# A change to a kernel

A Trainium2 kernel in raw Bass for eight cores. Each change is traced through the code before it is run; then its result is given, and at the end why.

## The inputs

From the reference program:

~~~python
kernel_name = 'mk_seq_preln_d1_jaxref_2048_3bf881'
def setup_inputs(seed: int = 0):
    np.random.seed(seed)
    _w = jnp.asarray
    def _L0_attn_setup():
        import jax, jax.numpy as jnp
        import numpy as np
        HIDDEN = 2048
        NUM_HEADS = 16
        HEAD_DIM = HIDDEN // NUM_HEADS
        RANK = 64
        BATCH = 1
        SEQ = 2048
        key = jax.random.key(seed)
        k1, k2, k3, k4, k5 = jax.random.split(key, 5)
        s_in = 0.02
        return {'hidden_states': jax.random.normal(k1, (BATCH, SEQ, HIDDEN), jnp.float32), 'Wq': jax.random.normal(k2, (RANK, HIDDEN), jnp.float32) * s_in, 'Wk': jax.random.normal(k3, (RANK, HIDDEN), jnp.float32) * s_in, 'Wv': jax.random.normal(k4, (HIDDEN, HIDDEN), jnp.float32) * s_in, 'Wo': jax.random.normal(k5, (HIDDEN, HIDDEN), jnp.float32) * s_in}
    _L0_attn_in = _L0_attn_setup()
    def _L0_ffn_setup():
        import jax, jax.numpy as jnp
        import numpy as np
        B, S, D, H = (4, 2048, 2048, 8192)
        def fwht(x):
            orig_shape = x.shape
            n = orig_shape[-1]
            x = x.reshape(-1, n)
            h = 1
            while h < n:
                xb = x.reshape(-1, n // (2 * h), 2, h)
                a = xb[:, :, 0, :]
                b = xb[:, :, 1, :]
                x = jnp.stack([a + b, a - b], axis=2).reshape(-1, n)
                h *= 2
            scale = jnp.asarray(1.0 / np.sqrt(n), dtype=x.dtype)
            return (x * scale).reshape(orig_shape)
        key = jax.random.key(seed)
        kx, k1, k2, k3 = jax.random.split(key, 4)
        x = jax.random.normal(kx, (B, S, D), dtype=jnp.float32)
        W1 = jax.random.normal(k1, (H, D), dtype=jnp.float32) * (1.0 / np.sqrt(D))
        W2 = jax.random.normal(k2, (D, H), dtype=jnp.float32) * (1.0 / np.sqrt(H))
        W3 = jax.random.normal(k3, (H, D), dtype=jnp.float32) * (1.0 / np.sqrt(D))
        return {'x': x, 'W1': W1, 'W2': W2, 'W3': W3}
    _L0_ffn_in = _L0_ffn_setup()
    _d = {
        "L0_attn_hidden_states": _L0_attn_in["hidden_states"],
        "L0_attn_Wq": _L0_attn_in["Wq"],
        "L0_attn_Wk": _L0_attn_in["Wk"],
        "L0_attn_Wv": _L0_attn_in["Wv"],
        "L0_attn_Wo": _L0_attn_in["Wo"],
        "L0_ffn_W1": _L0_ffn_in["W1"],
        "L0_ffn_W2": _L0_ffn_in["W2"],
        "L0_ffn_W3": _L0_ffn_in["W3"],
    }
    _x0 = _d["L0_attn_hidden_states"]
    _d["L0_attn_hidden_states"] = jax.random.normal(jax.random.fold_in(jax.random.key(seed), 1), (2, 4096, 2048), dtype=_x0.dtype)
    del _x0
    return _d
~~~

## The kernel

This version passes the check below. Parts that the changes do not touch are left out, as marked.

~~~python
import numpy as np
import ml_dtypes
import concourse.bass as bass
import concourse.mybir as mybir
from concourse.bass_utils import run_bass_kernel_spmd
from contextlib import ExitStack
F32 = mybir.dt.float32
BF16 = mybir.dt.bfloat16
U8 = mybir.dt.uint8
AF = mybir.ActivationFunctionType
ALU = mybir.AluOpType
AX = mybir.AxisListType.X
D = 2048
S = 4096
HD = 8192
NJ = S // 128
NG = NJ // 4
OWN = 1024
NI = OWN // 128
NA = HD // 128
EPS = 1e-5
FWHT_SCALE = 1.0 / float(np.sqrt(HD))
KB = 1024
TAIL = NA - 4
UNITS = ([(a + da, tt) for a in range(0, TAIL, 2) for tt in range(2) for da in range(2)]
         + [(a, tt) for tt in range(2) for a in range(TAIL, NA)])
UNIT_OF = {at: u for u, at in enumerate(UNITS)}
def build_program():
    nc = bass.Bass("TRN2", target_bir_lowering=False)
    xT = nc.dram_tensor("xT", [NJ, 128, D], F32, kind="ExternalInput").ap()
    wqkH = nc.dram_tensor("wqkH", [128, 16 * 128], F32, kind="ExternalInput").ap()
    wvH = nc.dram_tensor("wvH", [16, 128, 16 * 128], F32, kind="ExternalInput").ap()
    woH = nc.dram_tensor("woH", [4, 128, 4 * D], F32, kind="ExternalInput").ap()
    w1H = nc.dram_tensor("w1H", [NA, 128, 16 * 128], F32, kind="ExternalInput").ap()
    w3H = nc.dram_tensor("w3H", [NA, 128, 16 * 128], F32, kind="ExternalInput").ap()
    w2H = nc.dram_tensor("w2H", [64, 128, 4 * 512], F32, kind="ExternalInput").ap()
    h64p_in = nc.dram_tensor("h64p", [128, 128], BF16, kind="ExternalInput").ap()
    idt_in = nc.dram_tensor("idt", [128, 128], BF16, kind="ExternalInput").ap()
    out = nc.dram_tensor("out", [OWN, D], F32, kind="ExternalOutput").ap()
    x2_dram = nc.dram_tensor("x2_scratch", [OWN, D], F32, kind="Internal").ap()
    es = ExitStack()
    with es:
        def sb(name, shape, dtype):
            return es.enter_context(nc.sbuf_tensor(name, shape, dtype))
        def sem(name):
            return es.enter_context(nc.semaphore(name))
        def sems(name, n):
            return [sem(f"{name}{i}") for i in range(n)]
        idt = sb("idt_t", [128, 128], BF16)
        h64p = sb("h64p_t", [128, 128], BF16)
        onesf = sb("onesf", [128, 1], F32)
        eps_t = sb("eps_t", [128, 1], F32)
        bn = [sb(f"bn{i}", [128, 4, 6], F32) for i in range(2)]
        mv = sb("mv", [128, NJ, 2], F32)
        lnv = sb("lnv", [128, NJ], F32)
        rstd = sb("rstd", [128, NJ], F32)
        mx = sb("mx", [128, 8, NG + 1], F32)
        m_bf = sb("m_bf", [128, 8], BF16)
        linv = sb("linv", [128, 8], F32)
        pacc = sb("pacc", [128, 512], F32)
        lo_f = [pacc[:, :], sb("lo1", [128, 512], F32)[:, :]]
        ar = sb("arena", [128, 202 * KB], U8)
        R0, R1, R2, R3 = 0, 128 * KB, 160 * KB, 192 * KB
        def carve(off, dtype, *shape):
            nb = int(np.prod(shape)) * mybir.dt.size(dtype)
            ap = ar[:, off:off + nb].bitcast(dtype)
            if len(shape) == 2:
                ap = ap.rearrange("p (c t) -> p c t", c=shape[0], t=shape[1])
            if len(shape) == 3:
                ap = ap.rearrange("p (b c t) -> p b c t", b=shape[0], c=shape[1], t=shape[2])
            return ap
        y_tok = carve(R0, BF16, 4, NJ, 512)
        wo_sb = carve(R0, BF16, 16, D)
        u_sb = carve(R0 + 64 * KB, BF16, 16, OWN)
        y2n = [carve(R0 + (96 + 4 * i) * KB, BF16, 16, 128) for i in range(2)]
        xb = [carve(R0 + (104 + 8 * i) * KB, F32, 4, 512) for i in range(3)]
        hp = carve(R0, BF16, 64, OWN)
        pt = carve(R1, BF16, NJ, 512)
        wqk = carve(R1, BF16, 16, 128)
        wqk_f = carve(R1 + 4 * KB, F32, 16, 128)
        avg = carve(R1 + 12 * KB, F32, 128)
        kt = [carve(R1 + 13 * KB + KB * i, BF16, 4, 128) for i in range(2)]
        y2 = carve(R1, BF16, 16, OWN)
        yT = [carve(R2 + 16 * KB * i, BF16, 16, 512) for i in range(2)]
        z_sb = carve(R2, BF16, 16, OWN)
        w1_sb = [carve(R2 + 8 * KB * i, BF16, 16, 128) for i in range(4)]
        w3_sb = [carve(R2 + 8 * KB * i + 4 * KB, BF16, 16, 128) for i in range(4)]
        w2_sb = [carve(R2 + 4 * KB * i if i < 8 else R1 + 4 * KB * (i - 8), BF16, 4, 512)
                 for i in range(16)]
        kf = carve(R3, BF16, S)
        qf = carve(R3 + 8 * KB, BF16, OWN)
        wv_sb = [carve(R3, BF16, 16, 128), carve(R3 + 4 * KB, BF16, 16, 128),
                 carve(R0 + 96 * KB, BF16, 16, 128), carve(R0 + 100 * KB, BF16, 16, 128)]
        wv_early = [carve(R0 + 88 * KB, BF16, 16, 128), carve(R0 + 92 * KB, BF16, 16, 128)]
        sg = [carve(R3 + KB * i, BF16, 512) for i in range(6)]
        h1s = [carve(R3 + 6 * KB + 2 * KB * i, BF16, OWN) for i in range(2)]
        x3 = [carve(R3 + 2 * KB * i, F32, 512) for i in range(4)]
        pair = [es.enter_context(nc.psum_tensor(f"pp{i}", [128, 1024], F32)) for i in range(4)]
        bank = [pair[i // 2][:, (i % 2) * 512:(i % 2 + 1) * 512] for i in range(8)]
        bank_t = [b.bitcast(BF16).rearrange("p (c t) -> p c t", c=8, t=128) for b in bank]
        bank_bf = [b.bitcast(BF16) for b in bank]
        s_cst = sem("s_cst")
        s_idt = sem("s_idt")
        s_wqk = sem("s_wqk")
        s_wm = sem("s_wm")
        s_wc = sem("s_wc")
        s_x = sems("s_xld", NJ)
        s_bn = sem("s_bn")
        s_mv = sem("s_mv")
        s_rs = sem("s_rs")
        s_nmD = sem("s_nmD")
        s_T = sem("s_T")
        s_Te = sem("s_Te")
        s_K = sem("s_K")
        s_ks = sem("s_ks")
        s_kT = sem("s_kT")
        s_kf = sem("s_kf")
        s_S = sem("s_S")
        s_rm = sem("s_rm")
        s_mb = sem("s_mb")
        s_tr = sem("s_tr")
        s_aug = sem("s_aug")
        s_ST = sem("s_ST")
        s_exp = sem("s_exp")
        s_ay = sem("s_ay")
        s_z = sem("s_z")
        s_lred = sem("s_lred")
        s_l = sem("s_l")
        s_linv = sem("s_linv")
        s_wv = sems("s_wv", 4)
        s_v = sem("s_v")
        s_u = sem("s_u")
        s_wo = sems("s_wo", 4)
        s_wom = sem("s_wom")
        s_xb = sems("s_xb", 3)
# ... lines 136 to 153 left out
        s_h64 = sem("s_h64")
        s_h2e = sem("s_h2e")
        s_h2d = sem("s_h2d")
        s_w2 = sems("s_w2_", 16)
        s_w2m = sem("s_w2m")
        s_dn = sem("s_dn")
        s_x2l = sems("s_x2l", 4)
        s_x3 = sem("s_x3")
        s_out = sems("s_out", 4)
        N_CST = 4
        LAST = (NG - 1) * 512
        M1 = NJ + 4
        def wv_buf(i):
            return wv_early[i - 2] if i in (2, 3) else wv_sb[i % 4]
        def burst_base(i):
            return 4 if i < 18 else 0
        def kf_count(g):
            return g + 1 + min(g + 1, 2)
        def pool_program(e):
            def load_x(jc):
                e.dma_start(out=y_tok[:, :, jc, :],
                            in_=xT[jc, :, :].rearrange("p (b t) -> p b t", b=4, t=512)).then_inc(s_x[jc], 16)
            for jc in range(NJ):
                load_x(jc)
            def load_wv(i):
                e.dma_start(out=wv_buf(i).rearrange("p c q -> p (c q)"),
                            in_=wvH[i, :, :]).then_inc(s_wv[i % 4], 16)
            def load_wo(q):
                e.dma_start(out=wo_sb[:, 4 * q:4 * q + 4, :].rearrange("p c o -> p (c o)"),
                            in_=woH[q, :, :]).then_inc(s_wo[q], 16)
            e.wait_ge(s_ST, 32)
            load_wv(0)
            load_wv(1)
            e.wait_ge(s_ay, 20)
            load_wo(0)
            load_wo(1)
            e.wait_ge(s_ay, 24)
            load_wo(2)
            load_wo(3)
            e.wait_ge(s_ay, 28)
            load_wv(2)
            load_wv(3)
            for i in range(4, 16):
                if i == 6:
                    e.wait_ge(s_ay, 32)
                e.wait_ge(s_v, i - 3)
                load_wv(i)
            for a in range(NA):
                if a == 0:
                    e.wait_ge(s_v, 16)
                if a >= 4:
                    e.wait_ge(s_g, UNIT_OF[a - 4, 1] + 1)
                e.dma_start(out=w1_sb[a % 4].rearrange("p c q -> p (c q)"),
                            in_=w1H[a, :, :]).then_inc(s_w1[a % 4], 16)
                if a >= 4:
                    e.wait_ge(s_lm, UNIT_OF[a - 4, 1] + 1)
                e.dma_start(out=w3_sb[a % 4].rearrange("p c q -> p (c q)"),
                            in_=w3H[a, :, :]).then_inc(s_w3[a % 4], 16)
            for q in range(64):
                if q < 8:
                    if q % 2 == 0:
                        e.wait_ge(s_g, UNIT_OF[60 + q // 2, 1] + 1)
                    else:
                        e.wait_ge(s_lm, UNIT_OF[60 + q // 2, 1] + 1)
                elif q < 16:
                    e.wait_ge(s_lm, 128)
                else:
                    ob, bq = divmod(q, 16)
                    e.wait_ge(s_w2m, (2 * ob - 1) * 16 + bq + 1)
                e.dma_start(out=w2_sb[q % 16].rearrange("p c o -> p (c o)"),
                            in_=w2H[q, :, :]).then_inc(s_w2[q % 16], 16)
        def sp_program(e):
            e.dma_start(out=wqk_f.rearrange("p c q -> p (c q)"), in_=wqkH[:, :]).then_inc(s_wqk, 16)
            e.dma_start(out=idt[:, :], in_=idt_in[:, :]).then_inc(s_idt, 16)
            e.dma_start(out=h64p[:, :], in_=h64p_in[:, :]).then_inc(s_idt, 16)
            def load_xb(ic):
                e.dma_start(out=xb[ic % 3].rearrange("p b t -> p (b t)"),
                            in_=xT[ic, :, :]).then_inc(s_xb[ic % 3], 16)
            e.wait_ge(s_ay, 32)
            for ic in range(3):
                load_xb(ic)
            for ic in range(NI):
                e.wait_ge(s_x2, 4 * ic + 4)
                e.dma_start(out=x2_dram[ic * 128:(ic + 1) * 128, :],
                            in_=xb[ic % 3].rearrange("p b t -> p (b t)")).then_inc(s_xst[ic % 3], 16)
                e.wait_ge(s_y2n, ic + 1)
                if ic >= 1:
                    e.wait_ge(s_y2t, 16 * ic)
                e.dma_start_transpose(out=y2[:, :, ic * 128:(ic + 1) * 128],
                                      in_=y2n[ic % 2].rearrange("p c t -> p (c t)")).then_inc(s_y2t, 16)
                if ic + 3 < NI:
                    e.wait_ge(s_xst[ic % 3], 16 * (ic // 3 + 1))
                    load_xb(ic + 3)
            e.wait_ge(s_xst[0], 48)
            e.wait_ge(s_xst[1], 48)
            e.wait_ge(s_xst[2], 32)
            e.wait_ge(s_wom, 32)
            e.wait_ge(s_y2t, 16 * NI)
            for m in range(30):
                e.wait_ge(s_h1e, 4 * m + 4)
                for da in range(2):
                    for s in range(2):
                        row = s * 64 + 2 * m + da
                        e.dma_start(out=hp[row:row + 1, :, :],
                                    in_=h1s[s][da * 64:(da + 1) * 64, :]).then_inc(s_sc, 16)
            for tt in range(2):
                e.wait_ge(s_h1e, 4 * (30 + tt) + 4)
                for j in range(2):
                    for da in range(2):
                        row = TAIL + 2 * j + da
                        e.dma_start(out=hp[row:row + 1, :, tt * 512:(tt + 1) * 512],
                                    in_=h1s[0][da * 64:(da + 1) * 64, j * 512:(j + 1) * 512]
                                    ).then_inc(s_sct[tt], 16)
            e.wait_ge(s_sc, 64 * 30)
            for tt in range(2):
                e.wait_ge(s_sct[tt], 128)
            e.wait_ge(s_h, 256)
            for n in range(32):
                p, tc = divmod(n, 4)
                ob, tg = divmod(p, 2)
                tch = tg * 4 + tc
                if n >= 4:
                    e.wait_ge(s_out[n % 4], 16 * (n // 4))
                e.dma_start(out=x3[n % 4],
                            in_=x2_dram[tch * 128:(tch + 1) * 128,
                                        ob * 512:(ob + 1) * 512]).then_inc(s_x2l[n % 4], 16)
            for k in range(4):
                e.wait_ge(s_out[k], 16 * 8)
        def act_program(e):
            def rs(b):
                two = slice(2 * b, 2 * b + 2)
                e.wait_ge(s_mv, 2 * b + 2)
                e.activation(lnv[:, two], mv[:, two, 1], AF.Ln, bias=eps_t[:, :]).then_inc(s_rs, 1)
                e.wait_ge(s_rs, 2 * b + 1)
                e.activation(rstd[:, two], lnv[:, two], AF.Exp, scale=-0.5).then_inc(s_rs, 1)
            def t_evict(jc):
                g, j4 = divmod(jc, 4)
                if g >= 2 and j4 == 0:
                    e.wait_ge(s_K, 4 * (g - 1))
                for h in range(2):
                    n = 2 * jc + h
                    e.wait_ge(s_T, n + 1)
                    e.copy(yT[g % 2][:, 8 * h:8 * h + 8, j4 * 128:(j4 + 1) * 128],
                           bank_t[n % 4]).then_inc(s_Te, 1)
            def k_scale(jc):
                g, j4 = divmod(jc, 4)
                w = 128 if g < 2 else 64
                e.wait_ge(s_rs, 2 * (jc // 2) + 2)
                e.wait_ge(s_K, 2 * (jc // 2) + 2)
                if g >= 2 and j4 == 0:
                    e.wait_ge(s_kT, g - 1)
                e.activation(kt[g % 2][:, j4, 0:w], bank[4][:, j4 * 128:j4 * 128 + w], AF.Identity,
                             scale=rstd[:, jc:jc + 1]).then_inc(s_ks, 1)
            def kf_evict(g):
                e.wait_ge(s_kT, g + 1)
                cols = slice(g * 512, (g + 1) * 512)
                if g < 2:
                    e.copy(qf[0:64, cols], bank_bf[5][0:64, 0:512]).then_inc(s_kf, 1)
                    e.copy(kf[0:64, cols], bank_bf[5][64:128, 0:512]).then_inc(s_kf, 1)
                else:
                    e.copy(kf[0:64, cols], bank_bf[5][0:64, 0:512]).then_inc(s_kf, 1)
            def kf_evict_pair(h):
                e.wait_ge(s_kT, NG + h)
                e.copy(kf[0:64, LAST + 256 * h:LAST + 256 * (h + 1)],
                       bank_bf[5][0:64, 256 * h:256 * (h + 1)]).then_inc(s_kf, 1)
            e.wait_ge(s_cst, N_CST)
            for slot in range(1, NJ):
                t_evict(slot - 1)
                if slot % 2 == 0:
                    rs((slot - 2) // 2)
                if slot % 2 == 1 and slot >= 3:
                    k_scale(slot - 3)
                    k_scale(slot - 2)
                if slot % 4 == 3 and slot >= 7:
                    kf_evict((slot - 7) // 4)
            t_evict(NJ - 1)
            kf_evict_pair(0)
            rs(NJ // 2 - 1)
            k_scale(NJ - 2)
            k_scale(NJ - 1)
            kf_evict_pair(1)
            for hf in range(2):
                if hf == 1:
                    e.wait_ge(s_ay, 16)
                    e.wait_ge(s_lred, 8)
                for jp in range(16):
                    e.wait_ge(s_ST, 16 * hf + jp + 1)
                    e.activation(pt[:, 2 * jp:2 * jp + 2, :], pair[jp % 2][:, :],
                                 AF.Exp).then_inc(s_exp, 1)
                for dc in range(16):
                    e.wait_ge(s_ay, 16 * hf + dc + 1)
                    b = 4 + dc if dc < 4 else dc % 4
                    e.copy(z_sb[:, dc, hf * 512:(hf + 1) * 512], bank[b]).then_inc(s_z, 1)
            for i in range(16):
                e.wait_ge(s_v, i + 1)
                e.copy(u_sb[:, i, :], pair[i % 4][:, :]).then_inc(s_u, 1)
            def rs2(ic):
                e.wait_ge(s_mv2, ic + 1)
                e.activation(lnv[:, ic:ic + 1], mv[:, ic, 1:2], AF.Ln, bias=eps_t[:, :]).then_inc(s_rs2, 1)
                e.wait_ge(s_rs2, 2 * ic + 1)
                e.activation(rstd[:, ic:ic + 1], lnv[:, ic:ic + 1], AF.Exp, scale=-0.5).then_inc(s_rs2, 1)
            for ic in range(NI):
                rs2(ic)
            def silu(u):
                e.wait_ge(s_g, u + 1)
                if u >= 6:
                    e.wait_ge(s_h, 8 * ((u - 6) // 4 + 1))
                e.activation(sg[u % 6], bank[u % 2], AF.Silu).then_inc(s_silu, 1)
            def scatter_upper(tt):
                e.wait_ge(s_h1e, 4 * (30 + tt) + 4)
                for j in range(2):
                    for da in range(2):
                        row = 64 + TAIL + 2 * j + da
                        e.dma_start(out=hp[row:row + 1, :, tt * 512:(tt + 1) * 512],
                                    in_=h1s[1][da * 64:(da + 1) * 64, j * 512:(j + 1) * 512]
                                    ).then_inc(s_sct[tt], 16)
            def lo_copy(m):
                e.wait_ge(s_h, 8 * m + 8)
                if m >= 1:
                    e.wait_ge(s_h1e, 4 * m)
                for j in range(2):
                    e.copy(lo_f[j], bank[4 + 2 * j]).then_inc(s_lo, 1)
# ... lines 376 to 382 left out
            def h2_evict(i):
                for j in range(2):
                    t = 2 * i + j
                    cols = slice((i // 16) * 512, (i // 16) * 512 + 512)
                    k = t % 32
                    e.wait_ge(s_h64, 4 * t + 4)
                    e.activation(hp[:, 2 * k, cols], bank[burst_base(i) + 2 * j], AF.Copy,
                                 scale=FWHT_SCALE).then_inc(s_h2e, 1)
            for i in range(4):
                h2_evict(i)
# ... lines 393 to 404 left out
                            in_=x3[n % 4]).then_inc(s_out[n % 4], 16)
        def dve_program(e):
            e.memset(onesf[:, :], 1.0).then_inc(s_cst, 1)
            e.memset(eps_t[:, :], EPS).then_inc(s_cst, 1)
            e.memset(avg, 1.0 / D).then_inc(s_cst, 1)
            e.memset(kf[64:65, :], 1.0).then_inc(s_cst, 1)
            def center():
                e.wait_ge(s_wm, 1)
                e.tensor_tensor(wqk, wqk_f, bank[7][:, 0:128].unsqueeze(1).broadcast_to([128, 16, 128]),
                                ALU.subtract).then_inc(s_wc, 1)
            def stats(jc):
                e.wait_ge(s_x[jc], 16)
                for b in range(4):
                    e.bn_stats(bn[jc % 2][:, b, :], y_tok[:, b, jc, :]).then_inc(s_bn, 1)
                e.wait_ge(s_bn, 4 * jc + 4)
                e.bn_aggr(mv[:, jc, :], bn[jc % 2][:, :, :]).then_inc(s_mv, 1)
            def norm(jc):
                e.wait_ge(s_rs, 2 * (jc // 2) + 2)
                e.wait_ge(s_T, 2 * jc + 2)
                yv = y_tok[:, :, jc, :]
                e.tensor_scalar(yv, yv, mv[:, jc, 0:1], rstd[:, jc:jc + 1],
                                ALU.subtract, ALU.mult).then_inc(s_nmD, 1)
            def row_max(n, ic, g, b):
                e.wait_ge(s_S, n + 1)
                e.reduce_max(mx[:, ic, g:g + 1], bank[b], axis=AX).then_inc(s_rm, 1)
            def row_max_pair(h):
                for k in range(2):
                    e.wait_ge(s_S, NJ - 4 + 4 * h + 2 * k + 2)
                    e.reduce_max(mx[:, 2 * k:2 * k + 2, NG - 1 + h:NG + h],
                                 bank[2 * h + k].rearrange("p (i t) -> p i t", i=2, t=256),
                                 axis=AX).then_inc(s_rm, 2)
            def max_row(hf, b):
                e.wait_ge(s_rm, M1 + 32 * hf)
                e.reduce_max(m_bf[:, 4 * hf:4 * hf + 4], mx[:, 4 * hf:4 * hf + 4, 0:NG + 1 - hf],
                             axis=AX).then_inc(s_mb, 1)
                e.wait_ge(s_tr, hf + 1)
                e.tensor_scalar_mul(qf[64:65, hf * 512:(hf + 1) * 512], bank_bf[b][0:1, 0:512],
                                    -1.0).then_inc(s_aug, 1)
            def l_reduce(hf, k):
                e.wait_ge(s_exp, 16 * hf + 16)
                if hf == 1:
                    e.wait_ge(s_l, 1)
                e.reduce_sum(pacc[:, 64 * k:64 * k + 64],
                             pt[:, :, 64 * k:64 * k + 64].rearrange("p j i -> p i j"),
                             axis=AX).then_inc(s_lred, 1)
            def l_inverse(hf):
                e.wait_ge(s_l, hf + 1)
                e.reciprocal(linv[:, 4 * hf:4 * hf + 4], bank[4][:, 0:4]).then_inc(s_linv, 1)
            def row_max0(n):
                row_max(n, n % 4, n // 4, 6 + n % 2)
            for slot in range(NJ):
                stats(slot)
                if slot == 1:
                    center()
                if slot >= 8:
                    row_max0(slot - 8)
            row_max0(NJ - 8)
            row_max0(NJ - 7)
            norm(0)
            row_max0(NJ - 6)
            row_max0(NJ - 5)
            norm(1)
            row_max_pair(0)
            row_max_pair(1)
            max_row(0, 4)
            for jc in range(2, NJ):
                norm(jc)
            for k in range(8):
                for m in range(4 * k, 4 * k + 4):
                    row_max(M1 + m, 4 + m // 8, m % 8, 4 + m % 4)
                l_reduce(0, k)
            max_row(1, 5)
            l_inverse(0)
            for k in range(8):
                l_reduce(1, k)
            l_inverse(1)
            def norm2(ic):
                e.wait_ge(s_rs2, 2 * ic + 2)
                if ic >= 2:
                    e.wait_ge(s_y2t, 16 * (ic - 1))
                e.tensor_scalar(y2n[ic % 2].rearrange("p c t -> p (c t)"),
                                xb[ic % 3].rearrange("p b t -> p (b t)"),
                                mv[:, ic, 0:1], rstd[:, ic:ic + 1],
                                ALU.subtract, ALU.mult).then_inc(s_y2n, 1)
            e.wait_ge(s_v, 16)
            for ic in range(NI):
                e.wait_ge(s_xb[ic % 3], 16 * (ic // 3 + 1))
                for ob in range(4):
# ... lines 493 to 501 left out
                    e.wait_ge(s_x2, n + 1)
                    e.bn_stats(bn[ic % 2][:, ob, :], xv).then_inc(s_bn2, 1)
                e.wait_ge(s_bn2, 4 * ic + 4)
                e.bn_aggr(mv[:, ic, :], bn[ic % 2][:, :, :]).then_inc(s_mv2, 1)
            norm2(NI - 1)
            def combine(m):
                e.wait_ge(s_h, 8 * m + 8)
                if 1 <= m <= 30:
                    e.wait_ge(s_sc, 64 * m)
                if m == 31:
                    e.wait_ge(s_sct[0], 128)
                for j in range(2):
                    cols = slice(j * 512, (j + 1) * 512)
                    bank_b = bank[4 + 2 * j + 1]
                    e.wait_ge(s_lo, 2 * m + j + 1)
                    e.tensor_tensor(h1s[0][:, cols], lo_f[j], bank_b, ALU.add).then_inc(s_h1e, 1)
                    e.tensor_tensor(h1s[1][:, cols], lo_f[j], bank_b, ALU.subtract).then_inc(s_h1e, 1)
# ... lines 519 to 524 left out
            def h2_evict(i):
                for j in range(2):
                    t = 2 * i + j
                    cols = slice((i // 16) * 512, (i // 16) * 512 + 512)
                    k = t % 32
                    e.wait_ge(s_h64, 4 * t + 4)
                    e.tensor_scalar_mul(hp[:, 2 * k + 1, cols], bank[burst_base(i) + 2 * j + 1],
                                        FWHT_SCALE).then_inc(s_h2d, 1)
            def residual(n):
                p, tc = divmod(n, 4)
                e.wait_ge(s_dn, n + 1)
                e.wait_ge(s_x2l[n % 4], 16 * (n // 4 + 1))
                e.tensor_tensor(x3[n % 4], x3[n % 4], bank[4 * (p % 2) + tc], ALU.add).then_inc(s_x3, 1)
            for i in range(4):
                h2_evict(i)
            combine(31)
            for i in range(4, 18):
                h2_evict(i)
            for n in range(4):
                residual(n)
            for i in range(18, 32):
                h2_evict(i)
            for n in range(4, 32):
                residual(n)
        def pe_program(e):
            def y_cols(jc, dc):
                return y_tok[:, dc // 4, jc, (dc % 4) * 128:(dc % 4 + 1) * 128]
            def transposes(jc):
                e.wait_ge(s_x[jc], 16)
                for h in range(2):
                    n = 2 * jc + h
                    if n >= 4:
                        e.wait_ge(s_Te, n - 3)
                    for c in range(8):
                        mm = e.transpose(bank_t[n % 4][:, c, :], y_cols(jc, 8 * h + c), idt[:, :])
                    mm.then_inc(s_T, 1)
            def center_mean():
                e.wait_ge(s_wqk, 16)
                e.wait_ge(s_cst, N_CST)
                for c in range(16):
                    mm = e.matmul(bank[7][:, 0:128], avg, wqk_f[:, c, :], start=(c == 0), stop=(c == 15))
                mm.then_inc(s_wm, 1)
            def k_tok(jc):
                g, j4 = divmod(jc, 4)
                w = 128 if g < 2 else 64
                if jc == 0:
                    e.wait_ge(s_wc, 1)
                e.wait_ge(s_Te, 2 * jc + 2)
                if jc >= 2 and jc % 2 == 0:
                    e.wait_ge(s_ks, jc)
                for c in range(16):
                    mm = e.matmul(bank[4][:, j4 * 128:j4 * 128 + w],
                                  yT[g % 2][:, c, j4 * 128:(j4 + 1) * 128], wqk[:, c, 128 - w:128],
                                  start=(c == 0), stop=(c == 15))
                mm.then_inc(s_K, 1)
            def k_transpose(g):
                w = 128 if g < 2 else 64
                e.wait_ge(s_ks, 4 * g + 4)
                if g >= 1:
                    e.wait_ge(s_kf, kf_count(g - 1))
                for j4 in range(4):
                    mm = e.transpose(bank_bf[5][0:w, j4 * 128:(j4 + 1) * 128], kt[g % 2][:, j4, 0:w], idt[:, :])
                mm.then_inc(s_kT, 1)
            def score(n, ii, j, b):
                e.matmul(bank[b], qf[0:64, ii * 128:(ii + 1) * 128], kf[0:64, j * 512:(j + 1) * 512],
                         start=True, stop=True).then_inc(s_S, 1)
            def score0(g, ic):
                n = 4 * g + ic
                if ic == 0:
                    e.wait_ge(s_kf, kf_count(g))
                if n >= 2:
                    e.wait_ge(s_rm, n - 1)
                score(n, ic, g, 6 + n % 2)
            def max_transpose(hf, b):
                e.wait_ge(s_mb, hf + 1)
                for ic in range(4):
                    mm = e.transpose(bank_bf[b][0:1, ic * 128:(ic + 1) * 128],
                                     m_bf[:, 4 * hf + ic:4 * hf + ic + 1], idt[:, :])
                mm.then_inc(s_tr, 1)
            def scores_t(hf, jp):
                if jp >= 2:
                    e.wait_ge(s_exp, 16 * hf + jp - 1)
                for h in range(2):
                    jc = 2 * jp + h
                    mm = e.matmul(bank[2 * (jp % 2) + h], kf[0:65, jc * 128:(jc + 1) * 128],
                                  qf[0:65, hf * 512:(hf + 1) * 512], start=True, stop=True)
                mm.then_inc(s_ST, 1)
            def l_matmul(hf):
                e.wait_ge(s_lred, 8 * hf + 8)
                for ic in range(4):
                    mm = e.matmul(bank[4][:, ic:ic + 1], pacc[:, ic * 128:(ic + 1) * 128], onesf[:, :],
                                  start=True, stop=True)
                mm.then_inc(s_l, 1)
            e.wait_ge(s_idt, 32)
            def k_transpose_pair(h):
                e.wait_ge(s_ks, NJ - 2 + 2 * h)
                e.wait_ge(s_kf, kf_count(NG - 2) + h)
                for j4 in (2 * h, 2 * h + 1):
                    mm = e.transpose(bank_bf[5][0:64, j4 * 128:(j4 + 1) * 128], kt[(NG - 1) % 2][:, j4, 0:64],
                                     idt[:, :])
                mm.then_inc(s_kT, 1)
            def score0_pair(h):
                e.wait_ge(s_kf, kf_count(NG - 2) + 1 + h)
                e.wait_ge(s_Te, 2 * NJ)
                for ic in range(4):
                    e.matmul(bank[2 * h + ic // 2][:, (ic % 2) * 256:(ic % 2 + 1) * 256],
                             qf[0:64, ic * 128:(ic + 1) * 128],
                             kf[0:64, LAST + 256 * h:LAST + 256 * (h + 1)],
                             start=True, stop=True).then_inc(s_S, 1)
            for slot in range(NJ):
                if slot == 1:
                    center_mean()
                if slot >= 2:
                    k_tok(slot - 2)
                if slot % 4 == 2 and slot >= 6:
                    k_transpose((slot - 6) // 4)
                if slot >= 8:
                    score0(*divmod(slot - 8, 4))
                transposes(slot)
            k_tok(NJ - 2)
            k_transpose_pair(0)
            score0(NG - 2, 0)
            score0(NG - 2, 1)
            k_tok(NJ - 1)
            score0(NG - 2, 2)
            score0(NG - 2, 3)
            score0_pair(0)
            k_transpose_pair(1)
            score0_pair(1)
            max_transpose(0, 4)
            for hf in range(2):
                e.wait_ge(s_aug, hf + 1)
                e.wait_ge(s_rm, M1 + 32 * hf)
                if hf == 0:
                    e.wait_ge(s_Te, 64)
                else:
                    e.wait_ge(s_z, 14)
                scores_t(hf, 0)
# ... lines 663 to 666 left out
                for jp in range(16):
                    e.wait_ge(s_exp, 16 * hf + jp + 1)
                    for jc in (2 * jp, 2 * jp + 1):
                        if hf == 0:
                            e.wait_ge(s_nmD, jc + 1)
                        for dc in range(4):
                            mm = e.matmul(bank[4 + dc], y_cols(jc, dc), pt[:, jc, :],
                                          start=(jc == 0), stop=(jc == NJ - 1))
                            if jc == NJ - 1:
                                mm.then_inc(s_ay, 1)
                    if jp + 2 < 16:
                        scores_t(hf, jp + 2)
                for dc in range(4, 16):
                    if dc >= 8:
                        e.wait_ge(s_z, 16 * hf + dc - 3)
                    for jc in range(NJ):
                        mm = e.matmul(bank[dc % 4], y_cols(jc, dc), pt[:, jc, :],
                                      start=(jc == 0), stop=(jc == NJ - 1))
                    mm.then_inc(s_ay, 1)
                    if hf == 0 and dc < 12:
                        for m in range(4 * (dc - 4), 4 * (dc - 4) + 4):
                            if m < 4:
                                e.wait_ge(s_z, m + 1)
                            else:
                                e.wait_ge(s_rm, M1 + m - 3)
                            score(M1 + m, 4 + m // 8, m % 8, 4 + m % 4)
                    if hf == 0 and dc == 13:
                        e.wait_ge(s_rm, M1 + 32)
                        max_transpose(1, 5)
                    if dc == 13:
                        e.wait_ge(s_z, 16 * hf + 4)
                        l_matmul(hf)
            for i in range(16):
# ... lines 700 to 704 left out
                for c in range(16):
# ... lines 706 to 709 left out
                    for hf in range(2):
                        mm = e.matmul(bank[2 * (i % 4) + hf], wv_buf(i)[:, c, :],
                                      z_sb[:, c, hf * 512:(hf + 1) * 512],
                                      start=(c == 0), stop=(c == 15))
                mm.then_inc(s_v, 1)
            for ic in range(NI):
                for ob in range(4):
                    n = 4 * ic + ob
                    if n >= 6:
                        e.wait_ge(s_x2, n - 5)
                    for c in range(16):
                        if n == 0:
                            if c % 4 == 0:
                                e.wait_ge(s_wo[c // 4], 16)
                            e.wait_ge(s_u, max(c + 1, 13))
                        mm = e.matmul(bank[n % 6], u_sb[:, c, ic * 128:(ic + 1) * 128],
                                      wo_sb[:, c, ob * 512:(ob + 1) * 512],
                                      start=(c == 0), stop=(c == 15))
                    mm.then_inc(s_wom, 1)
            def had(m):
                lo, hi = slice(0, 64), slice(64, 128)
                e.wait_ge(s_hid, 4 * m + 4)
                if m >= 1:
                    e.wait_ge(s_h1e, 4 * m)
                for j in range(2):
                    bank_a, bank_b = bank[4 + 2 * j], bank[4 + 2 * j + 1]
                    x, y = sg[(4 * m + 2 * j) % 6], sg[(4 * m + 2 * j + 1) % 6]
                    e.matmul(bank_a[lo, :], h64p[lo, 0:64], x[lo, :], start=True, stop=True).then_inc(s_h, 1)
                    e.matmul(bank_b[lo, :], h64p[hi, 64:128], x[hi, :], start=True, stop=True).then_inc(s_h, 1)
                    e.matmul(bank_a[hi, :], h64p[lo, 0:64], y[lo, :], start=True, stop=True).then_inc(s_h, 1)
                    e.matmul(bank_b[hi, :], h64p[hi, 64:128], y[hi, :], start=True, stop=True).then_inc(s_h, 1)
            for u in range(128):
# ... lines 742 to 744 left out
                if u < 2:
                    e.wait_ge(s_x2, 31 + u)
                else:
                    e.wait_ge(s_silu, u - 1)
                for c in range(16):
# ... lines 750 to 824 left out
            for i in range(16):
                e.wait_ge(s_h2e, min(2 * (i + 16) + 2, 64) if i else 36)
                e.wait_ge(s_h2d, 2 * (i + 16) + 2 if i else 36)
                for b in range(4 * i, 4 * i + 4):
                    down(1, b)
                if 18 + i < 32:
                    if i == 0:
                        e.wait_ge(s_x3, 4)
                    else:
                        e.wait_ge(s_h2e, 2 * (17 + i) + 2)
                        e.wait_ge(s_h2d, 2 * (17 + i) + 2)
# ... lines 836 to 839 left out
        with nc.Block() as block:
# ... lines 841 to 844 left out
            block.tensor(pe_program)
    return nc
def _hadamard(n):
    h = np.array([[1.0]], dtype=np.float32)
    while h.shape[0] < n:
        h = np.block([[h, h], [h, -h]])
    return h
def _down_rows():
    rows = np.empty((64, 128), dtype=np.int64)
    a = np.arange(64) * 128
    for k in range(32):
        rows[2 * k, 0:64] = a + 2 * k
        rows[2 * k, 64:128] = a + 2 * k + 1
        rows[2 * k + 1, 0:64] = a + 64 + 2 * k + 1
        rows[2 * k + 1, 64:128] = a + 64 + 2 * k
    return rows
def prep_inputs(L0_attn_hidden_states, L0_attn_Wq, L0_attn_Wk, L0_attn_Wv,
                L0_attn_Wo, L0_ffn_W1, L0_ffn_W2, L0_ffn_W3):
# ... lines 863 to 869 left out
    base = {
        "wqkH": np.ascontiguousarray(
            wqkT.reshape(16, 128, 128).transpose(1, 0, 2).reshape(128, 16 * 128)),
        "wvH": np.ascontiguousarray(
            wvT.reshape(16, 128, 16, 128).transpose(2, 1, 0, 3).reshape(16, 128, 16 * 128)),
        "woH": np.ascontiguousarray(
            woT.reshape(4, 4, 128, D).transpose(0, 2, 1, 3).reshape(4, 128, 4 * D)),
        "w1H": np.ascontiguousarray(
# ... lines 878 to 880 left out
        "w2H": np.ascontiguousarray(
            w2T[_down_rows()].reshape(16, 4, 128, 4, 512).transpose(3, 0, 2, 1, 4).reshape(64, 128, 4 * 512)),
        "idt": np.eye(128, dtype=ml_dtypes.bfloat16),
    }
    h64 = _hadamard(64)
# ... lines 886 to 890 left out
    for core in range(8):
        b, r = core // 4, core % 4
        m = dict(base)
        m["xT"] = np.ascontiguousarray(np.roll(x[b], -r * OWN, axis=0).reshape(NJ, 128, D))
        in_maps.append(m)
    return in_maps
def kernel(**inputs):
    in_maps = prep_inputs(**inputs)
    nc = build_program()
    res = run_bass_kernel_spmd(nc, in_maps, core_ids=list(range(8)))
    out = np.empty((2, S, D), dtype=np.float32)
    for core in range(8):
        b, r = core // 4, core % 4
        out[b, r * OWN:(r + 1) * OWN, :] = res.results[core]["out"]
    return out
~~~

## The check

Each version is built for the chip and then run in the instruction-level simulator with its race detector on. The run must end, and the outputs must be finite and agree with the reference within bounds. A version can fail by a data race, a semaphore race, a deadlock, NaN or inf, wrong values, a read of memory that it has not written, or a refusal by the build. The simulator fills memory that was never written with NaN and refuses most reads of bytes that still belong to an earlier tile. The race detector takes semaphore waits and drains, with what follows from them, as order. Queue order serves between TensorE's matmuls and transposes, except in the row-tile case below; on another engine it does not order a compute instruction's write after an earlier compute instruction's read, whatever the distance. It also counts as data races, when nothing orders them, two engines on one PSUM bank and 32-partition quadrant, reads included; two matmuls from different row tiles of one tiling mode into one bank and quadrant; and two Pool instructions in which different Q7 cores both read or both write the same 16 partitions, the cores being counted from each operand's start partition. A wait on an engine's compute instruction covers its earlier compute instructions. Most reads of SBUF or PSUM bytes last written under another tensor's name are refused, padding included.

## Change 1, to the kernel above

~~~diff
--- before.py
+++ after.py
@@ -52,6 +52,7 @@
         eps_t = sb("eps_t", [128, 1], F32)
         bn = [sb(f"bn{i}", [128, 4, 6], F32) for i in range(2)]
         mv = sb("mv", [128, NJ, 2], F32)
+        xs = sb("xs", [128, 3, 2], F32)
         lnv = sb("lnv", [128, NJ], F32)
         rstd = sb("rstd", [128, NJ], F32)
         mx = sb("mx", [128, 8, NG + 1], F32)
@@ -69,7 +70,7 @@
             if len(shape) == 3:
                 ap = ap.rearrange("p (b c t) -> p b c t", b=shape[0], c=shape[1], t=shape[2])
             return ap
-        y_tok = carve(R0, BF16, 4, NJ, 512)
+        y_tok = carve(R0, BF16, NJ, D)
         wo_sb = carve(R0, BF16, 16, D)
         u_sb = carve(R0 + 64 * KB, BF16, 16, OWN)
         y2n = [carve(R0 + (96 + 4 * i) * KB, BF16, 16, 128) for i in range(2)]
@@ -79,6 +80,7 @@
         wqk = carve(R1, BF16, 16, 128)
         wqk_f = carve(R1 + 4 * KB, F32, 16, 128)
         avg = carve(R1 + 12 * KB, F32, 128)
+        sq = carve(R1 + 16 * KB, BF16, D)
         kt = [carve(R1 + 13 * KB + KB * i, BF16, 4, 128) for i in range(2)]
         y2 = carve(R1, BF16, 16, OWN)
         yT = [carve(R2 + 16 * KB * i, BF16, 16, 512) for i in range(2)]
@@ -91,7 +93,6 @@
         qf = carve(R3 + 8 * KB, BF16, OWN)
         wv_sb = [carve(R3, BF16, 16, 128), carve(R3 + 4 * KB, BF16, 16, 128),
                  carve(R0 + 96 * KB, BF16, 16, 128), carve(R0 + 100 * KB, BF16, 16, 128)]
-        wv_early = [carve(R0 + 88 * KB, BF16, 16, 128), carve(R0 + 92 * KB, BF16, 16, 128)]
         sg = [carve(R3 + KB * i, BF16, 512) for i in range(6)]
         h1s = [carve(R3 + 6 * KB + 2 * KB * i, BF16, OWN) for i in range(2)]
         x3 = [carve(R3 + 2 * KB * i, F32, 512) for i in range(4)]
@@ -107,6 +108,7 @@
         s_x = sems("s_xld", NJ)
         s_bn = sem("s_bn")
         s_mv = sem("s_mv")
+        s_as = sem("s_as")
         s_rs = sem("s_rs")
         s_nmD = sem("s_nmD")
         s_T = sem("s_T")
@@ -162,42 +164,39 @@
         s_out = sems("s_out", 4)
         N_CST = 4
         LAST = (NG - 1) * 512
+        ACT_STATS = (8, 16, 24)
         M1 = NJ + 4
         def wv_buf(i):
-            return wv_early[i - 2] if i in (2, 3) else wv_sb[i % 4]
+            return wv_sb[i % 4]
         def burst_base(i):
             return 4 if i < 18 else 0
+        def dve_stats(n):
+            return n - sum(1 for jc in ACT_STATS if jc < n)
         def kf_count(g):
             return g + 1 + min(g + 1, 2)
         def pool_program(e):
             def load_x(jc):
-                e.dma_start(out=y_tok[:, :, jc, :],
-                            in_=xT[jc, :, :].rearrange("p (b t) -> p b t", b=4, t=512)).then_inc(s_x[jc], 16)
+                e.dma_start(out=y_tok[:, jc, :], in_=xT[jc, :, :]).then_inc(s_x[jc], 16)
             for jc in range(NJ):
                 load_x(jc)
             def load_wv(i):
                 e.dma_start(out=wv_buf(i).rearrange("p c q -> p (c q)"),
                             in_=wvH[i, :, :]).then_inc(s_wv[i % 4], 16)
-            def load_wo(q):
-                e.dma_start(out=wo_sb[:, 4 * q:4 * q + 4, :].rearrange("p c o -> p (c o)"),
-                            in_=woH[q, :, :]).then_inc(s_wo[q], 16)
+            def load_wo(c):
+                e.dma_start(out=wo_sb[:, c, :],
+                            in_=woH[c // 4, :, (c % 4) * D:(c % 4 + 1) * D]).then_inc(s_wo[c // 4], 16)
             e.wait_ge(s_ST, 32)
             load_wv(0)
             load_wv(1)
-            e.wait_ge(s_ay, 20)
-            load_wo(0)
-            load_wo(1)
-            e.wait_ge(s_ay, 24)
-            load_wo(2)
-            load_wo(3)
-            e.wait_ge(s_ay, 28)
+            e.wait_ge(s_ay, 32)
             load_wv(2)
             load_wv(3)
             for i in range(4, 16):
-                if i == 6:
-                    e.wait_ge(s_ay, 32)
+                load_wo(i - 4)
                 e.wait_ge(s_v, i - 3)
                 load_wv(i)
+            for c in range(12, 16):
+                load_wo(c)
             for a in range(NA):
                 if a == 0:
                     e.wait_ge(s_v, 16)
@@ -223,13 +222,14 @@
                 e.dma_start(out=w2_sb[q % 16].rearrange("p c o -> p (c o)"),
                             in_=w2H[q, :, :]).then_inc(s_w2[q % 16], 16)
         def sp_program(e):
+            e.dma_start(out=idt[:, :], in_=idt_in[:, :]).then_inc(s_idt, 16)
+            e.wait_ge(s_x[0], 16)
             e.dma_start(out=wqk_f.rearrange("p c q -> p (c q)"), in_=wqkH[:, :]).then_inc(s_wqk, 16)
-            e.dma_start(out=idt[:, :], in_=idt_in[:, :]).then_inc(s_idt, 16)
             e.dma_start(out=h64p[:, :], in_=h64p_in[:, :]).then_inc(s_idt, 16)
             def load_xb(ic):
                 e.dma_start(out=xb[ic % 3].rearrange("p b t -> p (b t)"),
                             in_=xT[ic, :, :]).then_inc(s_xb[ic % 3], 16)
-            e.wait_ge(s_ay, 32)
+            e.wait_ge(s_v, 6)
             for ic in range(3):
                 load_xb(ic)
             for ic in range(NI):
@@ -282,10 +282,27 @@
         def act_program(e):
             def rs(b):
                 two = slice(2 * b, 2 * b + 2)
-                e.wait_ge(s_mv, 2 * b + 2)
+                e.wait_ge(s_mv, dve_stats(2 * b + 2))
+                if 2 * b in ACT_STATS:
+                    e.wait_ge(s_as, 4 * ACT_STATS.index(2 * b) + 4)
                 e.activation(lnv[:, two], mv[:, two, 1], AF.Ln, bias=eps_t[:, :]).then_inc(s_rs, 1)
                 e.wait_ge(s_rs, 2 * b + 1)
                 e.activation(rstd[:, two], lnv[:, two], AF.Exp, scale=-0.5).then_inc(s_rs, 1)
+            def row_sum(k):
+                jc = ACT_STATS[k]
+                e.wait_ge(s_x[jc], 16)
+                if k >= 1:
+                    e.wait_ge(s_as, 4 * k)
+                e.activation(sq, y_tok[:, jc, :], AF.Identity, accum_out=xs[:, k, 0:1]).then_inc(s_as, 1)
+                e.wait_ge(s_as, 4 * k + 1)
+                e.activation(mv[:, jc, 0:1], xs[:, k, 0:1], AF.Copy, scale=1.0 / D).then_inc(s_as, 1)
+            def row_var(k):
+                jc = ACT_STATS[k]
+                e.wait_ge(s_as, 4 * k + 2)
+                e.activation(sq, y_tok[:, jc, :], AF.Square, bias=mv[:, jc, 0:1], scale=-1.0,
+                             accum_out=xs[:, k, 1:2]).then_inc(s_as, 1)
+                e.wait_ge(s_as, 4 * k + 3)
+                e.activation(mv[:, jc, 1:2], xs[:, k, 1:2], AF.Copy, scale=1.0 / D).then_inc(s_as, 1)
             def t_evict(jc):
                 g, j4 = divmod(jc, 4)
                 if g >= 2 and j4 == 0:
@@ -319,6 +336,10 @@
             e.wait_ge(s_cst, N_CST)
             for slot in range(1, NJ):
                 t_evict(slot - 1)
+                if slot in ACT_STATS:
+                    row_sum(ACT_STATS.index(slot))
+                if slot - 1 in ACT_STATS:
+                    row_var(ACT_STATS.index(slot - 1))
                 if slot % 2 == 0:
                     rs((slot - 2) // 2)
                 if slot % 2 == 1 and slot >= 3:
@@ -413,15 +434,16 @@
                 e.tensor_tensor(wqk, wqk_f, bank[7][:, 0:128].unsqueeze(1).broadcast_to([128, 16, 128]),
                                 ALU.subtract).then_inc(s_wc, 1)
             def stats(jc):
+                r = dve_stats(jc)
                 e.wait_ge(s_x[jc], 16)
                 for b in range(4):
-                    e.bn_stats(bn[jc % 2][:, b, :], y_tok[:, b, jc, :]).then_inc(s_bn, 1)
-                e.wait_ge(s_bn, 4 * jc + 4)
-                e.bn_aggr(mv[:, jc, :], bn[jc % 2][:, :, :]).then_inc(s_mv, 1)
+                    e.bn_stats(bn[r % 2][:, b, :], y_tok[:, jc, 512 * b:512 * b + 512]).then_inc(s_bn, 1)
+                e.wait_ge(s_bn, 4 * r + 4)
+                e.bn_aggr(mv[:, jc, :], bn[r % 2][:, :, :]).then_inc(s_mv, 1)
             def norm(jc):
                 e.wait_ge(s_rs, 2 * (jc // 2) + 2)
                 e.wait_ge(s_T, 2 * jc + 2)
-                yv = y_tok[:, :, jc, :]
+                yv = y_tok[:, jc, :]
                 e.tensor_scalar(yv, yv, mv[:, jc, 0:1], rstd[:, jc:jc + 1],
                                 ALU.subtract, ALU.mult).then_inc(s_nmD, 1)
             def row_max(n, ic, g, b):
@@ -437,6 +459,8 @@
                 e.wait_ge(s_rm, M1 + 32 * hf)
                 e.reduce_max(m_bf[:, 4 * hf:4 * hf + 4], mx[:, 4 * hf:4 * hf + 4, 0:NG + 1 - hf],
                              axis=AX).then_inc(s_mb, 1)
+                if hf == 0:
+                    norm(0)
                 e.wait_ge(s_tr, hf + 1)
                 e.tensor_scalar_mul(qf[64:65, hf * 512:(hf + 1) * 512], bank_bf[b][0:1, 0:512],
                                     -1.0).then_inc(s_aug, 1)
@@ -453,21 +477,20 @@
             def row_max0(n):
                 row_max(n, n % 4, n // 4, 6 + n % 2)
             for slot in range(NJ):
-                stats(slot)
-                if slot == 1:
+                if slot not in ACT_STATS:
+                    stats(slot)
+                if slot == 2:
                     center()
                 if slot >= 8:
                     row_max0(slot - 8)
             row_max0(NJ - 8)
             row_max0(NJ - 7)
-            norm(0)
             row_max0(NJ - 6)
             row_max0(NJ - 5)
-            norm(1)
             row_max_pair(0)
             row_max_pair(1)
             max_row(0, 4)
-            for jc in range(2, NJ):
+            for jc in range(1, NJ):
                 norm(jc)
             for k in range(8):
                 for m in range(4 * k, 4 * k + 4):
@@ -548,7 +571,7 @@
                 residual(n)
         def pe_program(e):
             def y_cols(jc, dc):
-                return y_tok[:, dc // 4, jc, (dc % 4) * 128:(dc % 4 + 1) * 128]
+                return y_tok[:, jc, dc * 128:(dc + 1) * 128]
             def transposes(jc):
                 e.wait_ge(s_x[jc], 16)
                 for h in range(2):
@@ -615,7 +638,7 @@
                     mm = e.matmul(bank[4][:, ic:ic + 1], pacc[:, ic * 128:(ic + 1) * 128], onesf[:, :],
                                   start=True, stop=True)
                 mm.then_inc(s_l, 1)
-            e.wait_ge(s_idt, 32)
+            e.wait_ge(s_idt, 16)
             def k_transpose_pair(h):
                 e.wait_ge(s_ks, NJ - 2 + 2 * h)
                 e.wait_ge(s_kf, kf_count(NG - 2) + h)
@@ -632,9 +655,11 @@
                              kf[0:64, LAST + 256 * h:LAST + 256 * (h + 1)],
                              start=True, stop=True).then_inc(s_S, 1)
             for slot in range(NJ):
-                if slot == 1:
+                if slot == 2:
                     center_mean()
-                if slot >= 2:
+                if slot == 3:
+                    k_tok(0)
+                if slot >= 3:
                     k_tok(slot - 2)
                 if slot % 4 == 2 and slot >= 6:
                     k_transpose((slot - 6) // 4)
@@ -644,8 +669,8 @@
             k_tok(NJ - 2)
             k_transpose_pair(0)
             score0(NG - 2, 0)
+            k_tok(NJ - 1)
             score0(NG - 2, 1)
-            k_tok(NJ - 1)
             score0(NG - 2, 2)
             score0(NG - 2, 3)
             score0_pair(0)
@@ -720,7 +745,7 @@
                     for c in range(16):
                         if n == 0:
                             if c % 4 == 0:
-                                e.wait_ge(s_wo[c // 4], 16)
+                                e.wait_ge(s_wo[c // 4], 64)
                             e.wait_ge(s_u, max(c + 1, 13))
                         mm = e.matmul(bank[n % 6], u_sb[:, c, ic * 128:(ic + 1) * 128],
                                       wo_sb[:, c, ob * 512:(ob + 1) * 512],
~~~

### Trace

1. The hunks in order.
 - New `xs` [128,3,2] F32.
 - `y_tok` becomes [NJ, D] over the same 128 KB.
 - New `sq` at R1+16..20 KB.
 - `wv_early` goes, so `wv_buf(i)` is `wv_sb[i % 4]`.
 - New `s_as`, `ACT_STATS` = (8,16,24) and `dve_stats`.
 - Pool: `load_x` is rewritten. `load_wo` now runs per chunk (16 DMAs, four per `s_wo`) after `s_ay` 32.
 - SP: order is idt, wait `s_x[0]`, wqk_f, h64p. The xb gate becomes `s_v` 6.
 - ACT: `row_sum`, `row_var`, new waits in `rs`.
 - DVE: `stats` indexed by r, `center` at slot 2, `norm(0)` inside `max_row(0, 4)`.
 - PE: `s_idt` wait 32 to 16, `center_mean` at slot 2, `k_tok(0)` at slot 3, `k_tok(NJ - 1)` earlier, `s_wo` wait 16 to 64.

2. Space. The arena is 206848 B. The small tensors are 512 (idt, h64p), 8, 192 (bn), 256 (mv), 256 (lnv, rstd), 288 (mx), 16, 32 and 4096 (pacc, lo1), in all 5656. The total is 212504, and `xs` adds 24, giving 212528. The 208 KiB that the Trainium skill's SBUF page gives as roughly usable is 212992. Rounding each small tensor to 32 B adds under 100 B, so it fits.

3. Does `sq` collide? Before the exps, R1 holds wqk 0-4, wqk_f 4-12, avg 12-12.5 and kt 13-15 KB; 16-20 KB is free. Nothing reads `sq`. Its writers are chained: `row_var(k)` waits `s_as` 4k+2, and `row_sum(k)` waits 4k. Later `pt` writes the bytes from ACT, after `rs(12)` waited `s_as` 12. Closed.

4. ACT statistics, k=0, jc=8. Slot 8: `row_sum` waits `s_x[8]`, sums into `xs`, `s_as` 1; waits 1, writes the mean, `s_as` 2. Slot 9: `row_var` waits 2, Square of (mean − x) into `xs`, 3; waits 3, writes the variance, 4. `rs(4)` runs at slot 10, waiting `s_mv` dve_stats(10)=9 (jc 0..7 and 9) and `s_as` 4. For k=2, `rs(12)` at slot 26 waits `s_as` 12 and dve_stats(26)=23. The last, `rs(15)`, waits dve_stats(32)=29, which is the number of `stats` calls. The operands are an SBUF bias pointer, an immediate scale and an accumulator output, which the ScalarE pages allow. The values are mean and population variance. Closed.

5. `bn` rotation. jc=9 has r=8, `bn[0]`, and waits `s_bn` 36. Overwriting `bn[r % 2]` requires the aggregation r−2 to be done. The wait `s_bn` 4r inside `stats` r−1 covers that earlier DVE instruction. Because r is contiguous, the skipped tiles do not disturb it.

6. `norm` overwrites `y_tok[:, jc, :]` in place. Its earlier readers are the transposes (`s_T` 2jc+2) and either DVE `bn_stats` or ACT row passes. `s_rs` 2(jc//2)+2 covers both kinds. `norm(0)` now comes after the m_bf reduction and before the `s_tr` wait. Its own waits are long satisfied, so no cycle. `s_nmD` still counts 0,1,...,31 in order.

7. Early PE order. Slot 2: `center_mean` needs `s_wqk` and `s_cst`; DVE `center` after `stats(2)` waits `s_wm`. Slot 3: `k_tok(0)` waits `s_wc`, `s_Te` 2; `k_tok(1)` waits `s_Te` 4, produced at ACT slot 2. ACT slot 3 evicts transposes(2), already issued, then `k_scale(0)` waits `s_K` 2. Slot 4: `k_tok(2)` waits `s_ks` 2. No cycle. Bank 7 is next written by score n=1 at slot 9, behind `s_wc` through the k chain.

8. End of the score loop. `k_tok(31)` writes bank 4 columns after `k_tok(30)` waited `s_ks` 30. ACT reads bank 4 only at `s_K` 32, after both. It needs `s_Te` 64, which `t_evict(31)` produces before `kf_evict_pair(0)`. Closed.

9. Weights. Pool now waits `s_ay` 32 before `load_wv(2)` and the wo loads, so every PE read of `y_tok` is over. For `load_wv(i)`, `s_v` i−3 frees the buffer of i−4. The `s_wo[q]` semaphore gets 4 × 16 and the wait is 64, the whole sum, so no partial mix passes. xb (R0+104 KB up) loads after `s_v` 6, which follows the last attention matmul on PE. The PE waits on `s_wv` are left out.

10. `s_idt`. Two DMAs raise it: `out=idt[:, :]` and `out=h64p[:, :]`, each `then_inc(s_idt, 16)`. PE formerly waited 32, the sum of both; now `e.wait_ge(s_idt, 16)`. Can h64p's increments arrive at that wait? SP issues h64p after `e.wait_ge(s_x[0], 16)`, and nothing makes SP wait for idt to land. `s_x[0]` belongs to a Pool DMA that says nothing about idt. Nor does SP wait for PE to pass its first wait. So idt and h64p can be in flight together, and 16 can be a mix of their per-engine +1 increments, or h64p's alone. On HWDGE, the Trainium skill's DMA page says that only the full count means the data landed, and that two DMAs in flight on one semaphore can meet a wait early. That page also denies completion order within one queue.

11. Does a typical timing hide it? The small idt load usually lands before the x tile. Yet the wait remains unordered with h64p's increment, which is exactly the kind of wait a semaphore race describes.

12. A second consequence: who orders h64p before `had`? `had` reads `h64p[lo, 0:64]`, and its printed waits are `s_hid` and `s_h1e`. The removed 32 was a printed wait covering that load. `s_wqk` covers a different DMA. Parts of the burst are left out, and whether another wait orders this read, much later in the run, is not traced here.

13. Weighing. The statistics, layout, buffer and order changes close. The certain fault is the shared `s_idt` with wait 16: the increment of h64p is unordered with the first PE wait, on every schedule. It is met at the start of the run. The h64p read, a possible data race, ranks second because it comes far later. The forecast is a semaphore race.

Verdict before the run: it fails with a semaphore race (chance of passing: 6 in 100).

### Result

The version failed with a semaphore race.

~~~text
SemaphoreRace: SP (I-506) increments semaphore 101:s_idt from 16 to 32 and is not ordered after PE (I-3574)'s wait for it >= 16, which can be met by SP (I-503) (incremented it to 16) and also by this update: on hardware the wait may pass after either.
~~~

## Trying a fix

Step 10 found this fault: I-506 is SP's h64p load, raising s_idt from 16 to 32; I-503 is the idt load; I-3574 is PE's wait for 16. A separate count for h64p cures it, with a PE wait ahead of `had` for step 12's read.

~~~diff
--- before.py
+++ after.py
@@ -103,4 +103,5 @@
         s_cst = sem("s_cst")
         s_idt = sem("s_idt")
+        s_h64p = sem("s_h64p")
         s_wqk = sem("s_wqk")
         s_wm = sem("s_wm")
@@ -226,5 +227,5 @@
             e.wait_ge(s_x[0], 16)
             e.dma_start(out=wqk_f.rearrange("p c q -> p (c q)"), in_=wqkH[:, :]).then_inc(s_wqk, 16)
-            e.dma_start(out=h64p[:, :], in_=h64p_in[:, :]).then_inc(s_idt, 16)
+            e.dma_start(out=h64p[:, :], in_=h64p_in[:, :]).then_inc(s_h64p, 16)
             def load_xb(ic):
                 e.dma_start(out=xb[ic % 3].rearrange("p b t -> p (b t)"),
@@ -752,4 +753,5 @@
                                       start=(c == 0), stop=(c == 15))
                     mm.then_inc(s_wom, 1)
+            e.wait_ge(s_h64p, 16)
             def had(m):
                 lo, hi = slice(0, 64), slice(64, 128)
~~~

`s_idt` now has one producer and totals 16, so PE's first wait has a single meaning. The new PE wait stands after the `wo_sb` matmuls and before every FFN matmul, so it covers all likely reads of `h64p`, including left-out ones. SP issues that load without waiting for PE, so no cycle arises. One more semaphore likely fits. The remaining risk is a hidden fault in the statistics or buffer changes, or a left-out wait on `s_idt`. Chance of passing: 88 in 100.

The patched version passed the check.

The run confirms that neither the `s_idt` race nor any other fault is reported; the patched version was not run on a chip. The patch cures the fault and keeps change 1's late h64p load, at the price of one more semaphore. The wait before `had` was not tested alone, so the run does not prove the need for it. The forecast's word on left-out reads and `s_idt` waits was a guess. Another cure, not run here, would be to put PE's first wait back to 32; PE would then wait for h64p as well, which SP issues only after the first x tile.

## Why change 1 failed

A wait for part of the sum that several DMAs add to a semaphore is sound only if the increments left out come after the wait, or after the increments that it counts. The message states the case where neither holds. The earlier kernel waited for 32, the full sum.

A chip can be harmed: by the DMA page's rule on shared semaphores, PE could transpose with a partly loaded `idt`. SP's `s_x[0]` wait makes that less likely, but it does not order the two loads.

The trace in hindsight. The forecast was right. Step 10 decided it: two increments of 16, a wait of 16, no edge from PE back to SP, and no wait in SP for idt before it issues h64p.

The possible second fault in steps 12 and 13, h64p's load unordered with `had`, was not reported; a run that stops at its first fault would not reach it, so this run neither shows it nor rules it out. In the printed lines the 32 was the only wait that counted that load; the burst is partly left out. The patched version waits for h64p's own count before `had`, so it lacks that fault. Step 9 left the PE waits on `s_wv` to left-out lines. The passing run, in which the rest of change 1 stands, raised no complaint about the statistics, layout or weight order.

To carry over. When a wait on a semaphore that several DMAs raise is lowered below their sum, check that the remaining increments are ordered after the wait or after the increments that it counts, and list the later reads that the full count used to cover.
